# Quantised context product with residual, LayerNorm and top-two LoRA expert feed-forward

A Trainium2 kernel in raw Bass, and a series of changes to it. Each change is traced through the code, then its result is given.

The kernel handles eight tiles of 128 rows, four per batch entry, with five hand-written queues that are ordered only by semaphores. Sync loads x into `xs`, and context and base weights through the eight-slot `stage` ring; Vector and Scalar quantise x and the context into `a1` and `a2`, and TensorE forms their product in PSUM, which `sum_x1` adds to the residual in `xs`. `add_corr` adds the column part of the zero-point term, `statistics_y` and `scale_y` give the LayerNorm scales, and `make_y` writes the single buffer `y`, which TensorE transposes. `narrow` computes router logits and LoRA activations from high and low fp16 parts, `gate_tile` picks two experts, and `wide` plus `lora` accumulate the output that `sum_out` adds to `xs`. Tiles 0 and 1 are interleaved with weight preparation, and tiles 2 to 7 run in a loop on the Scalar and Vector queues; TensorE loops over tiles 2 to 6 and handles tile 7 after its loop.

## The inputs

The reference program's inputs, by name, type and shape:

~~~text
x: float32 [2, 512, 1024]
ctx_4096: float32 [2, 1024, 1024]
L0_xattn_x1_scale: float32 [1]
L0_xattn_x1_zp: float32 [1]
L0_xattn_x2_scale: float32 [1]
L0_xattn_x2_zp: float32 [1]
L0_ffn_W_base: float32 [1024, 1024]
L0_ffn_b_base: float32 [1024]
L0_ffn_W_router: float32 [8, 1024]
L0_ffn_A_stack: float32 [8, 16, 1024]
L0_ffn_B_stack: float32 [8, 1024, 16]
~~~

## The kernel

This version passes the check below.

~~~python
from contextlib import ExitStack
import concourse.bass as bass
from concourse import mybir
P = 128
ALU = mybir.AluOpType
ACT = mybir.ActivationFunctionType
AX = mybir.AxisListType
F32 = mybir.dt.float32
F32R = mybir.dt.float32r
F16 = mybir.dt.float16
BF16 = mybir.dt.bfloat16
U8 = mybir.dt.uint8
I32 = mybir.dt.int32
U32 = mybir.dt.uint32
OFFSET = 1024.0
OFFSET_PAIR = 0x64006400
MIDDLE = 128.0
EPS = 1e-5
Y_SCALE = 1024.0
W_TOP = 16384.0
FLOOR = 1e-30
EXPONENT = 0x7F800000
RSQRT_SEED = float(0x5F3759DF)
SCALING = 2.0
def xattn_ffn(nc, x, ctx_kv, quant, w_t, bias, ar_t, b_t, out):
    B, S, D = x.shape
    T = B * S // P
    K = D // P
    ER = b_t.shape[0]
    EX = 8
    RANK = ER // EX
    AR = ar_t.shape[1] // K
    H = 512
    NH = D // H
    N = B * K
    WARM_UP = 24
    KEEP_WARM = (2, 5, 3)
    RING = 8
    TB = T // B
    assert ER == P and AR == ER + EX and NH == 2 and K == RING and T == 8 and B == 2
    x_tiles = x.rearrange("b (t p) d -> (b t) p d", p=P)
    out_tiles = out.rearrange("b (t p) d -> (b t) p d", p=P)
    ctx_tiles = ctx_kv.rearrange("b (k p) n -> (b k) p n", p=P)
    w_tiles = w_t.rearrange("(k p) n -> k p n", p=P)
    with ExitStack() as stack:
        def sb(name, shape, dt):
            return stack.enter_context(nc.sbuf_tensor(name, shape, dt))
        def sem(name):
            return stack.enter_context(nc.semaphore(name))
        xs = sb("xs", [P, T, D], F32)
        stage = sb("stage", [P, RING, D], F32)
        a2 = sb("a2", [P, N, D], F16)
        a1 = sb("a1", [P, T, D], F16)
        a1_t = sb("a1_t", [P, 4, K, P], F16)
        corr = sb("corr", [P, B, D], F32)
        bias_sb = sb("bias_sb", [P, D], F32)
        b_raw = sb("b_raw", [P, D], F32)
        w_hi = sb("w_hi", [P, K, D], F16)
        w_lo = sb("w_lo", [P, K, D], F16)
        ar_raw = sb("ar_raw", [P, K, AR], F32)
        ar_hi = sb("ar_hi", [P, K, AR], F16)
        ar_lo = sb("ar_lo", [P, K, AR], F16)
        b_hi = sb("b_hi", [P, D], F32R)
        b_lo = sb("b_lo", [P, D], F32R)
        y = sb("y", [P, D], F32)
        yt_hi = sb("yt_hi", [P, 2, K, P], F16)
        yt_lo = sb("yt_lo", [P, 2, K, P], F16)
        junk = sb("junk", [P, 2, D], BF16)
        hc = sb("hc", [P, ER], F32)
        hct_hi = sb("hct_hi", [P, P], F32R)
        hct_lo = sb("hct_lo", [P, P], F32R)
        ident = sb("ident", [P, P], F32)
        ident16 = sb("ident16", [P, P], F16)
        ones16 = sb("ones16", [P, 3 * P], F16)
        ones_b = sb("ones_b", [P, P], BF16)
        diag = sb("diag", [P, 3, P], BF16)
        expert_i = sb("expert_i", [P, EX], I32)
        expert = sb("expert", [P, EX], F32)
        prm = sb("prm", [P, 4], F32)
        inv_s = sb("inv_s", [P, 4], F32)
        con = sb("con", [P, 16], F32)
        con_i = sb("con_i", [P, 1], I32)
        bny = sb("bny", [P, T, 2, 6], F32)
        mvy = sb("mvy", [P, T, 2], F32)
        mvx = sb("mvx", [P, T, 2], F32)
        bnx = sb("bnx", [P, T, 2, 6], F32)
        rsx = sb("rsx", [P, 5, T], F32)
        minus_half = sb("minus_half", [P, T], F32)
        root = sb("root", [P, 3, T], F32)
        peak = sb("peak", [P, 2 + K // 2], F32)
        top_w = sb("top_w", [P, 1], F32)
        power = sb("power", [P, 3], F32)
        scale = sb("scale", [P, 3], F32)
        root_scale = sb("root_scale", [P, 3], F32)
        ar_undo = sb("ar_undo", [P, 1], F32)
        q_scale = sb("q_scale", [P, T], F32)
        q_bias = sb("q_bias", [P, T], F32)
        rowsum = sb("rowsum", [P, T], F32)
        row_term = sb("row_term", [P, T], F32)
        y_scale = sb("y_scale", [P, T], F32)
        y_bias = sb("y_bias", [P, T], F32)
        top = sb("top", [P, 8], F32)
        top_i = sb("top_i", [P, 8], U32)
        top_f = sb("top_f", [P, 8], F32)
        gate = sb("gate", [P, 8], F32)
        c1 = sb("c1", [P, EX], F32)
        c2 = sb("c2", [P, EX], F32)
        cw = sb("cw", [P, EX], F32)
        ps = stack.enter_context(nc.psum_tensor("ps", [P, 8, H], F32))
        (s12, d1, z2c, col_scale, col_bias, row_scale, row_shift, centre_1, minus_centre, den_scale,
         w_undo, ratio) = (con[:, i:i + 1] for i in range(12))
        def s1_bank(t):
            return 2 * (t % 2) if t < TB else 6
        def a1_bank(t):
            return 4 + t % 2 if t < TB else 3
        def low_bytes(tile):
            return tile.bitcast(U8)[:, 0:2 * D:2]
        def ar_bank(t):
            return 3 if t == 1 else 2
        COLSUM_BANK = 6
        WARM_BANK = 5
        PEAK_BANK = 4
        YT_BANKS = slice(6, 8)
        OUT_BANK = [4, 0]
        LAST_PIECES = ((0, H), (H, H + H // 2), (H + H // 2, D))
        PEAKS = 2 + K // 2
        quant_in = sem("quant_in")
        x0_half = sem("x0_half")
        x_in = [sem(f"x_in{t}") for t in range(T)]
        stage_in = [sem(f"stage_in{r}") for r in range(RING)]
        ar_in, b_in, bias_in = sem("ar_in"), sem("b_in"), sem("bias_in")
        stored = sem("stored")
        ident_ready, iota_ready, ident16_ready, ones_ready = (sem(n) for n in ("ident_ready", "iota_ready",
                                                                              "ident16_ready", "ones_ready"))
        a1_filled, a1_rest_filled, a2_first_filled, a2_filled = sem("a1_filled"), sem("a1_rest_filled"), sem("a2_first_filled"), sem("a2_filled")
        consts_ready = sem("consts_ready")
        vec_step = sem("vec_step")
        x_scaled, x_measured, x_quantised = (sem(n) for n in ("x_scaled", "x_measured", "x_quantised"))
        a1_transposed, a1t_ready = sem("a1_transposed"), sem("a1t_ready")
        ctx_ready = sem("ctx_ready")
        stage1_done, x1_summed = sem("stage1_done"), sem("x1_summed")
        colsum_done, corr_ready = sem("colsum_done"), sem("corr_ready")
        x1_ready = sem("x1_ready")
        rows_summed = sem("rows_summed")
        peaks_act, diag_ready, peaks_done = sem("peaks_act"), sem("diag_ready"), sem("peaks_done")
        scale_ready, ar_hi_ready, ar_lo_ready = sem("scale_ready"), sem("ar_hi_ready"), sem("ar_lo_ready")
        w_hi_ready, w_lo_ready = sem("w_hi_ready"), sem("w_lo_ready")
        b_hi_ready, b_lo_ready = sem("b_hi_ready"), sem("b_lo_ready")
        y_measured, pool_step = sem("y_measured"), sem("pool_step")
        y_scaled, y_ready, y_transposed = sem("y_scaled"), sem("y_ready"), sem("y_transposed")
        first_half_hi, first_half_lo = sem("first_half_hi"), sem("first_half_lo")
        yt_hi_ready, yt_lo_ready = sem("yt_hi_ready"), sem("yt_lo_ready")
        ar_done = sem("ar_done")
        gate_diff, gate_exp, hc_ready = sem("gate_diff"), sem("gate_exp"), sem("hc_ready")
        hc_transposed, hct_hi_ready, hct_lo_ready = sem("hc_transposed"), sem("hct_hi_ready"), sem("hct_lo_ready")
        out_done, bias_added, out_summed = sem("out_done"), sem("bias_added"), sem("out_summed")
        def ctx_staged(n):
            return stage_in[n % RING], 16 if n < K else 48
        def w_staged(k):
            return stage_in[k], 32
        block = stack.enter_context(nc.Block())
        @block.sync
        def _(sp):
            def load_x(t):
                sp.dma_start(xs[:, t, :], x_tiles[t]).then_inc(x_in[t], 16)
            def load_ctx(n):
                if n >= K:
                    sp.wait_ge(w_lo_ready, n - K + 1)
                sp.dma_start(stage[:, n % RING, :], ctx_tiles[n]).then_inc(stage_in[n % RING], 16)
            def load_w(k):
                sp.wait_ge(ctx_ready, k + 1)
                sp.dma_start(stage[:, k, :], w_tiles[k]).then_inc(stage_in[k], 16)
            sp.dma_start(xs[:, 0, 0:H], x_tiles[0][:, 0:H]).then_inc(x0_half, 16)
            sp.dma_start(xs[:, 0, H:D], x_tiles[0][:, H:D]).then_inc(x_in[0], 16)
            for n in range(3):
                load_ctx(n)
            load_x(1)
            load_ctx(3)
            load_ctx(4)
            load_x(2)
            load_ctx(5)
            load_ctx(6)
            load_x(3)
            load_ctx(7)
            sp.dma_start(ar_raw[:, :, :].rearrange("p k c -> p (k c)"), ar_t).then_inc(ar_in, 16)
            for k in range(K):
                load_w(k)
            load_x(4)
            sp.dma_start(b_raw[:, :], b_t).then_inc(b_in, 16)
            sp.dma_start(bias_sb[:, :], bias.partition_broadcast(P)).then_inc(bias_in, 16)
            load_x(5)
            load_x(6)
            load_x(7)
            for n in range(K, N):
                load_ctx(n)
            for t in range(T - 1):
                sp.wait_ge(out_summed, t + 1)
                sp.dma_start(out_tiles[t], xs[:, t, :]).then_inc(stored, 16)
            for i, (start, end) in enumerate(LAST_PIECES):
                sp.wait_ge(out_summed, T + i)
                sp.dma_start(out_tiles[T - 1][:, start:end], xs[:, T - 1, start:end]).then_inc(stored, 16)
            sp.wait_ge(stored, 16 * (T - 1 + len(LAST_PIECES)))
        @block.gpsimd
        def _(pool):
            def fill(tile):
                return nc.gpsimd.memset(tile.rearrange("p t d -> p (t d)").bitcast(U32), OFFSET_PAIR)
            steps = [0]
            def then(ins):
                steps[0] += 1
                ins.then_inc(pool_step, 1)
                pool.wait_ge(pool_step, steps[0])
            def inverse_roots(mv, w):
                whole, guess, part = root[:, 0, w], root[:, 1, w], root[:, 2, w]
                then(nc.gpsimd.tensor_scalar(whole, mv[:, w, 1], EPS, None, ALU.add))
                then(nc.gpsimd.tensor_tensor(guess, whole, minus_half[:, w], ALU.pow))
                then(nc.gpsimd.tensor_tensor(part, whole, guess, ALU.mult))
                then(nc.gpsimd.tensor_tensor(part, part, guess, ALU.mult))
                then(nc.gpsimd.tensor_scalar(part, part, -0.5, 1.5, ALU.mult, ALU.add))
                then(nc.gpsimd.tensor_tensor(guess, guess, part, ALU.mult))
                return guess
            def scale_x(first, last):
                w = slice(first, last)
                pool.wait_ge(x_measured, last)
                inverse = inverse_roots(mvx, w)
                then(nc.gpsimd.tensor_scalar(q_scale[:, w], inverse, inv_s[:, 0:1], None, ALU.mult))
                then(nc.gpsimd.tensor_tensor(root[:, 2, w], mvx[:, w, 0], q_scale[:, w], ALU.mult))
                nc.gpsimd.tensor_scalar(q_bias[:, w], root[:, 2, w], -1.0, prm[:, 1:2], ALU.mult,
                                        ALU.add).then_inc(x_scaled, last - first)
            def scale_y(t):
                w = slice(t, t + 1)
                pool.wait_ge(y_measured, t + 1)
                inverse = inverse_roots(mvy, w)
                then(nc.gpsimd.tensor_scalar(y_scale[:, w], inverse, Y_SCALE, None, ALU.mult))
                then(nc.gpsimd.tensor_tensor(root[:, 2, w], mvy[:, w, 0], y_scale[:, w], ALU.mult))
                nc.gpsimd.tensor_scalar(y_bias[:, w], root[:, 2, w], -1.0, None, ALU.mult).then_inc(y_scaled, 1)
            def make_y(t):
                pool.wait_ge(y_scaled, t + 1)
                if t > 0:
                    pool.wait_ge(y_transposed, t)
                nc.gpsimd.tensor_scalar(y[:, :], xs[:, t, :], y_scale[:, t:t + 1], y_bias[:, t:t + 1], ALU.mult,
                                        ALU.add).then_inc(y_ready, 1)
            nc.gpsimd.memset(ident[:, :], 0.0).then_inc(ident_ready, 1)
            pool.wait_ge(ident_ready, 1)
            nc.gpsimd.affine_select(out=ident[:, :], in_=ident[:, :], compare_op=ALU.not_equal, fill=1.0,
                                    base=0, pattern=[[-1, P]], channel_multiplier=1).then_inc(ident_ready, 1)
            then(nc.gpsimd.memset(minus_half[:, :], -0.5))
            fill(a2[:, 4:8, :]).then_inc(a2_filled, 1)
            nc.gpsimd.iota(expert_i[:, :], pattern=[[1, EX]], base=0, channel_multiplier=0).then_inc(iota_ready, 1)
            fill(a1[:, 4:8, :]).then_inc(a1_rest_filled, 1)
            fill(a2[:, 8:16, :]).then_inc(a2_filled, 1)
            pool.wait_ge(consts_ready, 1)
            scale_x(1, 2)
            scale_x(2, 4)
            scale_y(0)
            make_y(0)
            scale_y(1)
            make_y(1)
            scale_y(2)
            scale_x(4, 5)
            scale_y(3)
            for t in range(2, T - 1):
                if t >= 3:
                    scale_y(t + 1)
                if t + 3 < T:
                    scale_x(t + 3, t + 4)
        @block.scalar
        def _(act):
            def quantise_ctx(n):
                if n < 4:
                    act.wait_ge(a2_first_filled, n // 2 + 1)
                elif n in (4, 8):
                    act.wait_ge(a2_filled, n // 4)
                act.wait_ge(*ctx_staged(n))
                nc.scalar.activation(low_bytes(a2[:, n, :]), stage[:, n % RING, :], ACT.Identity,
                                     bias=prm[:, 3:4], scale=inv_s[:, 2:3]).then_inc(ctx_ready, 1)
            def make_corr(b):
                act.wait_ge(colsum_done, b + 1)
                nc.scalar.activation(corr[:, b, :].rearrange("p (h n) -> p h n", h=NH),
                                     ps[:, COLSUM_BANK:COLSUM_BANK + NH, :], ACT.Identity,
                                     bias=col_bias, scale=col_scale).then_inc(corr_ready, 1)
            def sum_row(t):
                act.wait_ge(x_quantised, t + 1)
                act.wait_ge(peaks_act, PEAKS)
                if t >= 2:
                    act.wait_ge(rows_summed, t - 1)
                nc.scalar.activation(junk[:, t % 2, :], a1[:, t, :], ACT.Copy, bias=-OFFSET - MIDDLE,
                                     accum_out=rowsum[:, t:t + 1]).then_inc(rows_summed, 1)
            def peaks_ar():
                act.wait_ge(ar_in, 16)
                nc.scalar.activation(junk[:, 0, :].rearrange("p (k c) -> p k c", k=K), ar_raw[:, :, 0:ER], ACT.Abs,
                                     accum_out=peak[:, 0:1]).then_inc(peaks_act, 1)
                nc.scalar.activation(junk[:, 1, 0:K * EX].rearrange("p (k c) -> p k c", k=K), ar_raw[:, :, ER:AR],
                                     ACT.Abs, accum_out=peak[:, 1:2]).then_inc(peaks_act, 1)
            def peak_of_two_w(i):
                act.wait_ge(*w_staged(2 * i))
                act.wait_ge(*w_staged(2 * i + 1))
                act.wait_ge(peaks_act, i + 2)
                nc.scalar.activation(junk[:, :, :], stage[:, 2 * i:2 * i + 2, :], ACT.Abs,
                                     accum_out=peak[:, 2 + i:3 + i]).then_inc(peaks_act, 1)
            def split_ar():
                act.wait_ge(scale_ready, 1)
                for cols, i in ((slice(0, ER), 0), (slice(ER, AR), 1)):
                    nc.scalar.activation(ar_hi[:, :, cols], ar_raw[:, :, cols], ACT.Identity,
                                         scale=scale[:, i:i + 1]).then_inc(ar_hi_ready, 1)
            def split_w(k):
                act.wait_ge(scale_ready, 1)
                nc.scalar.activation(w_hi[:, k, :], stage[:, k, :], ACT.Identity,
                                     scale=scale[:, 2:3]).then_inc(w_hi_ready, 1)
            def split_b():
                act.wait_ge(b_in, 16)
                nc.scalar.activation(b_hi[:, :], b_raw[:, :], ACT.Copy).then_inc(b_hi_ready, 1)
            def make_y(t):
                act.wait_ge(y_scaled, t + 1)
                act.wait_ge(y_transposed, t)
                nc.scalar.activation(y[:, :], xs[:, t, :], ACT.Identity, bias=y_bias[:, t:t + 1],
                                     scale=y_scale[:, t:t + 1]).then_inc(y_ready, 1)
            def split_first_yt():
                act.wait_ge(y_transposed, 1)
                for h, ready in ((0, first_half_hi), (1, yt_hi_ready)):
                    nc.scalar.activation(yt_hi[:, 0, h * K // 2:(h + 1) * K // 2, :].rearrange("p k c -> p (k c)"),
                                         ps[:, YT_BANKS.start + h, :], ACT.Copy).then_inc(ready, 1)
            def split_yt(t):
                act.wait_ge(y_transposed, t + 1)
                nc.scalar.activation(yt_hi[:, t % 2, :, :].rearrange("p (h k) c -> p h (k c)", h=2),
                                     ps[:, YT_BANKS, :], ACT.Copy).then_inc(yt_hi_ready, 1)
            def gate_weight(t):
                act.wait_ge(gate_diff, t + 1)
                nc.scalar.activation(gate[:, 1:2], gate[:, 0:1], ACT.Exp, scale=ar_undo[:, 0:1]).then_inc(gate_exp, 1)
            def split_hct(t):
                act.wait_ge(hc_transposed, t + 1)
                nc.scalar.activation(hct_hi[:, :], ps[:, ar_bank(t), 0:P], ACT.Copy).then_inc(hct_hi_ready, 1)
            act.dma_start(prm[:, :], quant.partition_broadcast(P)).then_inc(quant_in, 16)
            act.wait_ge(ones_ready, 1)
            nc.scalar.activation(gate[:, 0:1], ones16[:, 0:1], ACT.Copy)
            act.wait_ge(quant_in, 16)
            act.wait_ge(consts_ready, 1)
            for n in range(K):
                quantise_ctx(n)
            peaks_ar()
            act.wait_ge(consts_ready, 2)
            make_corr(0)
            for i in range(K // 2):
                peak_of_two_w(i)
            split_first_yt()
            for k in range(K):
                split_w(k)
            split_yt(1)
            split_ar()
            split_b()
            for n in range(K, K + 6):
                quantise_ctx(n)
            gate_weight(0)
            for n in range(K + 6, N):
                quantise_ctx(n)
            split_hct(0)
            make_y(2)
            gate_weight(1)
            sum_row(0)
            split_yt(2)
            split_hct(1)
            make_corr(1)
            sum_row(1)
            for t in range(2, T):
                gate_weight(t)
                if t + 1 < T:
                    make_y(t + 1)
                sum_row(t)
                split_hct(t)
                if t + 1 < T:
                    split_yt(t + 1)
        @block.vector
        def _(dve):
            steps = [0]
            def then(ins):
                steps[0] += 1
                ins.then_inc(vec_step, 1)
                dve.wait_ge(vec_step, steps[0])
            def add_corr(t):
                dve.wait_ge(x1_summed, t + 1)
                dve.wait_ge(corr_ready, t // TB + 1)
                nc.vector.tensor_tensor(xs[:, t, :], xs[:, t, :], corr[:, t // TB, :], ALU.add).then_inc(x1_ready, 1)
                dve.wait_ge(x1_ready, t + 1)
            def statistics_y(t):
                nc.vector.bn_stats(bny[:, t, 0, :], xs[:, t, 0:H])
                then(nc.vector.bn_stats(bny[:, t, 1, :], xs[:, t, H:D]))
                nc.vector.bn_aggr(mvy[:, t, :], bny[:, t, :, :].rearrange("p a b -> p (a b)")).then_inc(y_measured, 1)
            def statistics_x(t):
                dve.wait_ge(x0_half if t == 0 else x_in[t], 16)
                nc.vector.bn_stats(bnx[:, t, 0, :], xs[:, t, 0:H])
                dve.wait_ge(x_in[t], 16)
                then(nc.vector.bn_stats(bnx[:, t, 1, :], xs[:, t, H:D]))
                nc.vector.bn_aggr(mvx[:, t, :], bnx[:, t, :, :].rearrange("p a b -> p (a b)")).then_inc(x_measured, 1)
            def scale_first_x():
                w = slice(0, 1)
                half, whole, product = rsx[:, 0, w], rsx[:, 1, w], rsx[:, 4, w]
                dve.wait_ge(x_measured, 1)
                mean, var = mvx[:, w, 0], mvx[:, w, 1]
                nc.vector.tensor_scalar(half, var, EPS, 0.5, ALU.add, ALU.mult)
                then(nc.vector.tensor_scalar(whole, var, EPS, None, ALU.add))
                then(nc.vector.tensor_scalar(rsx[:, 2, w].bitcast(I32), whole.bitcast(I32), -0.5, RSQRT_SEED,
                                             ALU.mult, ALU.add))
                for i in range(3):
                    old, new = rsx[:, 2 + i % 2, w], rsx[:, 3 - i % 2, w]
                    then(nc.vector.tensor_tensor(product, half, old, ALU.mult))
                    then(nc.vector.tensor_tensor(product, product, old, ALU.mult))
                    then(nc.vector.scalar_tensor_tensor(out=new, in0=product, scalar=-1.5, in1=old,
                                                        op0=ALU.add, op1=ALU.mult))
                nc.vector.tensor_scalar(q_scale[:, w], new, -1.0, inv_s[:, 0:1], ALU.mult, ALU.mult)
                then(nc.vector.tensor_tensor(product, mean, new, ALU.mult))
                nc.vector.tensor_scalar(q_bias[:, w], product, inv_s[:, 0:1], prm[:, 1:2], ALU.mult,
                                        ALU.add).then_inc(x_scaled, 1)
            def quantise_x(t):
                if t == 4:
                    dve.wait_ge(a1_rest_filled, 1)
                dve.wait_ge(x_scaled, t + 1)
                nc.vector.tensor_scalar(low_bytes(a1[:, t, :]), xs[:, t, :], q_scale[:, t:t + 1],
                                        q_bias[:, t:t + 1], ALU.mult, ALU.add).then_inc(x_quantised, 1)
            def take_a1t(t):
                dve.wait_ge(a1_transposed, t + 1)
                if t >= 4:
                    dve.wait_ge(stage1_done, t - 3)
                nc.vector.tensor_scalar(a1_t[:, t % 4, :, :].rearrange("p k c -> p (k c)"),
                                        ps[:, a1_bank(t), :].bitcast(F16), minus_centre, None,
                                        ALU.add).then_inc(a1t_ready, 1)
            def sum_x1(t):
                dve.wait_ge(stage1_done, t + 1)
                dve.wait_ge(x_quantised, t + 1)
                nc.vector.scalar_tensor_tensor(
                    out=xs[:, t, :].rearrange("p (h n) -> p h n", h=NH),
                    in0=ps[:, s1_bank(t):s1_bank(t) + 2, :], scalar=s12,
                    in1=xs[:, t, :].rearrange("p (h n) -> p h n", h=NH),
                    op0=ALU.mult, op1=ALU.add).then_inc(x1_summed, 1)
            def spread_peaks():
                dve.wait_ge(peaks_act, PEAKS)
                then(nc.vector.tensor_reduce(top_w[:, :], peak[:, 2:PEAKS], AX.X, ALU.max))
                for i, peaks in enumerate((peak[:, 0:1], peak[:, 1:2], top_w[:, :])):
                    nc.vector.tensor_scalar(diag[:, i, :], ident16[:, :], peaks, None, ALU.mult).then_inc(diag_ready, 1)
            def make_scales():
                dve.wait_ge(peaks_done, 1)
                then(nc.vector.tensor_reduce(power[:, :], ps[:, PEAK_BANK, 0:3 * P].rearrange("p (g n) -> p g n", g=3),
                                             AX.X, ALU.max))
                then(nc.vector.tensor_scalar(power[:, :], power[:, :], FLOOR, None, ALU.max))
                then(nc.vector.tensor_scalar(power[:, :].bitcast(I32), power[:, :].bitcast(I32), EXPONENT, None,
                                             ALU.bitwise_and))
                then(nc.vector.reciprocal(root_scale[:, :], power[:, :]))
                nc.vector.tensor_scalar(scale[:, :], root_scale[:, :], W_TOP, None, ALU.mult).then_inc(scale_ready, 1)
                nc.vector.tensor_scalar(ar_undo[:, :], power[:, 1:2], 1.0 / (W_TOP * Y_SCALE), None, ALU.mult)
                then(nc.vector.tensor_scalar(ratio, root_scale[:, 0:1], 1.0 / SCALING, None, ALU.mult))
                nc.vector.tensor_scalar(w_undo, power[:, 2:3], 1.0 / (W_TOP * Y_SCALE), None, ALU.mult)
                then(nc.vector.tensor_scalar(den_scale, power[:, 2:3], ratio, None, ALU.mult))
            def split_ar():
                dve.wait_ge(ar_hi_ready, 2)
                for cols, i in ((slice(0, ER), 0), (slice(ER, AR), 1)):
                    nc.vector.scalar_tensor_tensor(out=ar_lo[:, :, cols], in0=ar_raw[:, :, cols],
                                                   scalar=scale[:, i:i + 1], in1=ar_hi[:, :, cols],
                                                   op0=ALU.mult, op1=ALU.subtract).then_inc(ar_lo_ready, 1)
            def split_w(k):
                dve.wait_ge(w_hi_ready, k + 1)
                nc.vector.scalar_tensor_tensor(out=w_lo[:, k, :], in0=stage[:, k, :], scalar=scale[:, 2:3],
                                               in1=w_hi[:, k, :], op0=ALU.mult,
                                               op1=ALU.subtract).then_inc(w_lo_ready, 1)
            def split_b():
                dve.wait_ge(b_hi_ready, 1)
                nc.vector.tensor_tensor(b_lo[:, :], b_raw[:, :], b_hi[:, :].bitcast(F32),
                                        ALU.subtract).then_inc(b_lo_ready, 1)
            def split_first_yt():
                for h, hi_ready, lo_ready in ((0, first_half_hi, first_half_lo), (1, yt_hi_ready, yt_lo_ready)):
                    part = (slice(None), 0, slice(h * K // 2, (h + 1) * K // 2))
                    dve.wait_ge(hi_ready, 1)
                    nc.vector.tensor_tensor(yt_lo[part].rearrange("p k c -> p (k c)"), ps[:, YT_BANKS.start + h, :],
                                            yt_hi[part].rearrange("p k c -> p (k c)"),
                                            ALU.subtract).then_inc(lo_ready, 1)
            def split_yt(t):
                def halves(a):
                    return a.rearrange("p (h k) c -> p h (k c)", h=2)
                dve.wait_ge(yt_hi_ready, t + 1)
                nc.vector.tensor_tensor(halves(yt_lo[:, t % 2, :, :]), ps[:, YT_BANKS, :],
                                        halves(yt_hi[:, t % 2, :, :]), ALU.subtract).then_inc(yt_lo_ready, 1)
            def gate_tile(t):
                logits = ps[:, ar_bank(t), ER:AR]
                dve.wait_ge(ar_done, t + 1)
                then(nc.vector.max(top[:, :], logits))
                nc.vector.tensor_scalar(gate[:, 0:1], top[:, 1:2], top[:, 0:1], None,
                                        ALU.subtract).then_inc(gate_diff, 1)
                then(nc.vector.max_index(top_i[:, :], top[:, :], logits))
                then(nc.vector.tensor_copy(top_f[:, :], top_i[:, :]))
                dve.wait_ge(gate_exp, t + 1)
                then(nc.vector.tensor_scalar(gate[:, 2:3], gate[:, 1:2], 1.0, den_scale, ALU.add, ALU.mult))
                then(nc.vector.reciprocal(gate[:, 3:4], gate[:, 2:3]))
                nc.vector.tensor_scalar(c1[:, :], expert[:, :], top_f[:, 0:1], gate[:, 3:4], ALU.is_equal, ALU.mult)
                then(nc.vector.tensor_scalar(gate[:, 4:5], gate[:, 1:2], gate[:, 3:4], None, ALU.mult))
                then(nc.vector.tensor_scalar(c2[:, :], expert[:, :], top_f[:, 1:2], gate[:, 4:5],
                                             ALU.is_equal, ALU.mult))
                then(nc.vector.tensor_tensor(cw[:, :], c1[:, :], c2[:, :], ALU.add))
                if t > 0:
                    dve.wait_ge(hc_transposed, t)
                nc.vector.tensor_tensor(hc[:, :].rearrange("p (e r) -> p e r", e=EX),
                                        ps[:, ar_bank(t), 0:ER].rearrange("p (e r) -> p e r", e=EX),
                                        cw[:, :].unsqueeze(2).to_broadcast([P, EX, RANK]),
                                        ALU.mult).then_inc(hc_ready, 1)
            def split_hct(t):
                dve.wait_ge(hct_hi_ready, t + 1)
                nc.vector.tensor_tensor(hct_lo[:, :], ps[:, ar_bank(t), 0:P], hct_hi[:, :].bitcast(F32),
                                        ALU.subtract).then_inc(hct_lo_ready, 1)
            def add_bias(t):
                dve.wait_ge(rows_summed, t + 1)
                then(nc.vector.tensor_scalar(row_term[:, t:t + 1], rowsum[:, t:t + 1], row_shift, row_scale,
                                             ALU.add, ALU.mult))
                dve.wait_ge(y_ready, t + 1)
                dve.wait_ge(bias_in, 16)
                nc.vector.scalar_tensor_tensor(out=xs[:, t, :], in0=xs[:, t, :], scalar=row_term[:, t:t + 1],
                                               in1=bias_sb[:, :], op0=ALU.add, op1=ALU.add).then_inc(bias_added, 1)
            def sum_out(t):
                dve.wait_ge(out_done, t + 1)
                dve.wait_ge(bias_added, t + 1)
                nc.vector.scalar_tensor_tensor(
                    out=xs[:, t, :].rearrange("p (h n) -> p h n", n=H),
                    in0=ps[:, OUT_BANK[t % 2]:OUT_BANK[t % 2] + NH, :], scalar=w_undo,
                    in1=xs[:, t, :].rearrange("p (h n) -> p h n", n=H),
                    op0=ALU.mult, op1=ALU.add).then_inc(out_summed, 1)
            nc.vector.memset(ones16[:, :], 1.0).then_inc(ones_ready, 1)
            nc.vector.memset(ones_b[:, :], 1.0).then_inc(ones_ready, 1)
            nc.vector.memset(a2[:, 0:2, :].rearrange("p t d -> p (t d)").bitcast(U32),
                             OFFSET_PAIR).then_inc(a2_first_filled, 1)
            dve.wait_ge(ident_ready, 2)
            nc.vector.tensor_copy(ident16[:, :], ident[:, :]).then_inc(ident16_ready, 1)
            for tile, first, filled in ((a1, 0, a1_filled), (a2, 2, a2_first_filled), (a1, 2, a1_filled)):
                nc.vector.memset(tile[:, first:first + 2, :].rearrange("p t d -> p (t d)").bitcast(U32),
                                 OFFSET_PAIR).then_inc(filled, 1)
            dve.wait_ge(quant_in, 16)
            nc.vector.reciprocal(inv_s[:, 0:1], prm[:, 0:1])
            nc.vector.reciprocal(inv_s[:, 2:3], prm[:, 2:3]).then_inc(consts_ready, 1)
            nc.vector.tensor_scalar(s12, prm[:, 0:1], prm[:, 2:3], None, ALU.mult)
            nc.vector.tensor_scalar(z2c, prm[:, 3:4], OFFSET, None, ALU.add)
            then(nc.vector.tensor_scalar(centre_1, prm[:, 1:2], 0.0, 255.0, ALU.max, ALU.min))
            then(nc.vector.tensor_copy(con_i[:, :], centre_1))
            then(nc.vector.tensor_copy(centre_1, con_i[:, :]))
            nc.vector.tensor_scalar(minus_centre, centre_1, OFFSET, -1.0, ALU.add, ALU.mult)
            nc.vector.tensor_scalar(d1, centre_1, prm[:, 1:2], None, ALU.subtract)
            nc.vector.tensor_scalar(row_shift, centre_1, MIDDLE, -float(D), ALU.subtract, ALU.mult)
            then(nc.vector.tensor_scalar(row_scale, z2c, s12, -1.0, ALU.mult, ALU.mult))
            then(nc.vector.tensor_scalar(col_scale, d1, s12, None, ALU.mult))
            nc.vector.tensor_scalar(col_bias, col_scale, z2c, -float(D), ALU.mult, ALU.mult).then_inc(consts_ready, 1)
            dve.wait_ge(a1_filled, 2)
            statistics_x(0)
            scale_first_x()
            quantise_x(0)
            statistics_x(1)
            take_a1t(0)
            statistics_x(2)
            quantise_x(1)
            statistics_x(3)
            take_a1t(1)
            dve.wait_ge(iota_ready, 1)
            nc.vector.tensor_copy(expert[:, :], expert_i[:, :])
            sum_x1(0)
            quantise_x(2)
            take_a1t(2)
            add_corr(0)
            statistics_y(0)
            quantise_x(3)
            sum_x1(1)
            take_a1t(3)
            sum_x1(2)
            spread_peaks()
            make_scales()
            split_first_yt()
            add_corr(1)
            statistics_y(1)
            sum_x1(3)
            for k in range(4):
                split_w(k)
            split_yt(1)
            split_ar()
            for k in range(4, K):
                split_w(k)
            add_corr(2)
            statistics_y(2)
            gate_tile(0)
            split_b()
            statistics_x(4)
            split_hct(0)
            add_corr(3)
            statistics_y(3)
            gate_tile(1)
            quantise_x(4)
            split_yt(2)
            split_hct(1)
            add_bias(0)
            sum_out(0)
            add_bias(1)
            for t in range(2, T):
                gate_tile(t)
                if t + 2 < T:
                    take_a1t(t + 2)
                sum_out(t - 1)
                if t + 3 < T:
                    statistics_x(t + 3)
                if t + 2 < T:
                    sum_x1(t + 2)
                split_hct(t)
                add_bias(t)
                if t + 3 < T:
                    quantise_x(t + 3)
                if t + 1 < T:
                    split_yt(t + 1)
                if t + 2 < T:
                    add_corr(t + 2)
                    statistics_y(t + 2)
            last = T - 1
            dve.wait_ge(bias_added, T)
            for start, end in LAST_PIECES:
                dve.wait_ge(out_done, T + start // H)
                nc.vector.scalar_tensor_tensor(
                    out=xs[:, last, start:end],
                    in0=ps[:, OUT_BANK[1] + start // H, start % H:start % H + end - start],
                    scalar=w_undo, in1=xs[:, last, start:end],
                    op0=ALU.mult, op1=ALU.add).then_inc(out_summed, 1)
        @block.tensor
        def _(pe):
            def keep_warm(n):
                for _ in range(n):
                    nc.tensor.matmul(ps[:, WARM_BANK, 0:3 * P], ones16[:, 0:P], ones16[:, :], start=True, stop=True)
            def transpose_a1(t):
                pe.wait_ge(x_quantised, t + 1)
                if t == TB:
                    pe.wait_ge(x1_summed, TB)
                elif t >= 2:
                    pe.wait_ge(a1t_ready, t - 1 if t < TB else t)
                bank = ps[:, a1_bank(t), :].bitcast(F16)
                for k in range(K):
                    last = nc.tensor.transpose(bank[:, k * P:(k + 1) * P], a1[:, t, k * P:(k + 1) * P], ident16[:, :])
                last.then_inc(a1_transposed, 1)
            def column_sums(b, k):
                pe.wait_ge(ctx_ready, b * K + k + 1)
                for h in range(NH):
                    last = nc.tensor.matmul(ps[:, COLSUM_BANK + h, :], ones16[:, 0:P],
                                            a2[:, b * K + k, h * H:(h + 1) * H], start=k == 0, stop=k == K - 1)
                if k == K - 1:
                    last.then_inc(colsum_done, 1)
            def product(t, k):
                n = t // TB * K + k
                pe.wait_ge(ctx_ready, n + 1)
                for h in range(NH):
                    last = nc.tensor.matmul(ps[:, s1_bank(t) + h, :], a1_t[:, t % 4, k, :],
                                            a2[:, n, h * H:(h + 1) * H], start=k == 0, stop=k == K - 1)
                if k == K - 1:
                    last.then_inc(stage1_done, 1)
            def late_product(t):
                pe.wait_ge(a1t_ready, t + 1)
                pe.wait_ge(corr_ready, 2)
                for k in range(K):
                    product(t, k)
            def transpose_y(t):
                pe.wait_ge(y_ready, t + 1)
                bank = YT_BANKS.start
                for k in range(K):
                    last = nc.tensor.transpose(ps[:, bank + k // 4, (k % 4) * P:(k % 4 + 1) * P],
                                               y[:, k * P:(k + 1) * P], ident[:, :])
                last.then_inc(y_transposed, 1)
            def transpose_hc(t):
                pe.wait_ge(hc_ready, t + 1)
                nc.tensor.transpose(ps[:, ar_bank(t), 0:P], hc[:, :], ident[:, :]).then_inc(hc_transposed, 1)
            def narrow(t):
                dst = ps[:, ar_bank(t), 0:AR]
                p = t % 2
                for k in range(K):
                    nc.tensor.matmul(dst, yt_hi[:, p, k, :], ar_hi[:, k, :], start=k == 0, stop=False)
                    nc.tensor.matmul(dst, yt_hi[:, p, k, :], ar_lo[:, k, :], start=False, stop=False)
                    last = nc.tensor.matmul(dst, yt_lo[:, p, k, :], ar_hi[:, k, :], start=False, stop=k == K - 1)
                last.then_inc(ar_done, 1)
            def lora(t, halves=range(NH), stop=False):
                pe.wait_ge(hct_lo_ready, t + 1)
                for part, rhs in ((hct_hi, b_hi), (hct_hi, b_lo), (hct_lo, b_hi)):
                    for h in halves:
                        ins = nc.tensor.matmul(ps[:, OUT_BANK[t % 2] + h, :], part[:, :], rhs[:, h * H:(h + 1) * H],
                                               start=False, stop=stop and part is hct_lo)
                if stop:
                    ins.then_inc(out_done, 1)
            def wide(t, k, stop, halves=range(NH), parts=(0, 1, 2)):
                p = t % 2
                hi, lo = yt_hi[:, p, k, :], yt_lo[:, p, k, :]
                every = ((hi, w_hi), (hi, w_lo), (lo, w_hi))
                for i in parts:
                    part, rhs = every[i]
                    for h in halves:
                        ins = nc.tensor.matmul(ps[:, OUT_BANK[p] + h, :], part, rhs[:, k, h * H:(h + 1) * H],
                                               start=k == 0 and i == 0, stop=stop and i == 2)
                if stop:
                    ins.then_inc(out_done, 1)
            pe.wait_ge(ones_ready, 2)
            for _ in range(WARM_UP):
                nc.tensor.matmul(ps[:, COLSUM_BANK, 0:3 * P], ones16[:, 0:P], ones16[:, :], start=True, stop=True)
            column_sums(0, 0)
            keep_warm(KEEP_WARM[0])
            column_sums(0, 1)
            keep_warm(KEEP_WARM[1])
            pe.wait_ge(ident16_ready, 1)
            transpose_a1(0)
            column_sums(0, 2)
            keep_warm(KEEP_WARM[2])
            for t in range(TB):
                pe.wait_ge(a1t_ready, t + 1)
                if t >= 2:
                    pe.wait_ge(x1_summed, t - 1)
                for k in range(K):
                    if t == TB - 1 and k == 3:
                        pe.wait_ge(diag_ready, 3)
                        nc.tensor.matmul(ps[:, PEAK_BANK, 0:3 * P], ones_b[:, :],
                                         diag[:, :, :].rearrange("p g n -> p (g n)"),
                                         start=True, stop=True).then_inc(peaks_done, 1)
                    product(t, k)
                    if t == 0 and k >= 3:
                        column_sums(0, k)
                    if t + 1 < TB and k == 4:
                        transpose_a1(t + 1)
                    if t == TB - 1 and k == 4:
                        transpose_y(0)
            for k in range(K):
                pe.wait_ge(w_hi_ready, k + 1)
                if k == 0:
                    pe.wait_ge(first_half_lo, 1)
                if k == K // 2:
                    pe.wait_ge(yt_lo_ready, 1)
                wide(0, k, False, parts=(0, 2))
            transpose_y(1)
            pe.wait_ge(x1_summed, TB)
            pe.wait_ge(yt_lo_ready, 2)
            for k in range(K):
                wide(1, k, False, parts=(0, 2))
            pe.wait_ge(ar_lo_ready, 2)
            narrow(0)
            for k in range(K):
                pe.wait_ge(w_lo_ready, k + 1)
                wide(0, k, False, parts=(1,))
            narrow(1)
            transpose_hc(0)
            for k in range(K):
                wide(1, k, False, parts=(1,))
                if k == 4:
                    pe.wait_ge(b_lo_ready, 1)
                    lora(0, stop=True)
                if k == 6:
                    transpose_y(2)
            transpose_hc(1)
            pe.wait_ge(yt_lo_ready, 3)
            for k in range(K):
                column_sums(1, k)
            lora(1, stop=True)
            for t in range(2, T - 1):
                pe.wait_ge(yt_lo_ready, t + 1)
                narrow(t)
                pe.wait_ge(out_summed, t - 1)
                for k in range(K):
                    wide(t, k, k == K - 1)
                    if k == 0 and t + 2 < T:
                        transpose_a1(t + 2)
                    if k == 2 and t + 2 < T:
                        late_product(t + 2)
                    if k == 3:
                        transpose_hc(t)
                    if k == 4:
                        if t + 2 < T:
                            pe.wait_ge(x1_summed, t + 3)
                        transpose_y(t + 1)
                    if k == 5:
                        lora(t)
            last = T - 1
            pe.wait_ge(yt_lo_ready, T)
            narrow(last)
            pe.wait_ge(out_summed, last - 1)
            for h in range(NH):
                for k in range(K):
                    wide(last, k, False, [h])
                    if h == 0 and k == 5:
                        transpose_hc(last)
                lora(last, [h], stop=True)
def kernel(x, ctx_4096, L0_xattn_x1_scale, L0_xattn_x1_zp, L0_xattn_x2_scale, L0_xattn_x2_zp,
           L0_ffn_W_base, L0_ffn_b_base, L0_ffn_W_router, L0_ffn_A_stack, L0_ffn_B_stack):
    import numpy as np
    import concourse.bacc as bacc
    from concourse.bass_utils import run_bass_kernel_spmd as run
    D = x.shape[-1]
    experts, rank, _ = L0_ffn_A_stack.shape
    ar = np.concatenate([np.reshape(L0_ffn_A_stack, (experts * rank, D)), np.asarray(L0_ffn_W_router)])
    ar = np.transpose(np.reshape(ar.T, (D // P, P, experts * rank + experts)), (1, 0, 2))
    arrays = {
        "x": x, "ctx_kv": ctx_4096,
        "quant": np.concatenate([np.reshape(v, (1,)) for v in (L0_xattn_x1_scale, L0_xattn_x1_zp,
                                                               L0_xattn_x2_scale, L0_xattn_x2_zp)]),
        "w_t": np.transpose(L0_ffn_W_base), "bias": L0_ffn_b_base,
        "ar_t": np.reshape(ar, (P, -1)),
        "b_t": np.reshape(np.transpose(L0_ffn_B_stack, (0, 2, 1)), (experts * rank, D)),
    }
    arrays = {name: np.ascontiguousarray(a) for name, a in arrays.items()}
    nc = bacc.Bacc("TRN2", target_bir_lowering=False, num_devices=1)
    args = {name: nc.dram_tensor(f"in_{name}", a.shape, mybir.dt.from_np(a.dtype), kind="ExternalInput").ap()
            for name, a in arrays.items()}
    args["out"] = nc.dram_tensor("out_dram", x.shape, F32, kind="ExternalOutput").ap()
    xattn_ffn(nc, **args)
    result = run(nc, [{f"in_{name}": a for name, a in arrays.items()}], core_ids=[0])
    return result.results[0]["out_dram"]
~~~

## The check

Each version is built for the chip and then run in the instruction-level simulator with its race detector on. The run must end, and the outputs must be finite and agree with the reference within bounds. A version can fail by a data race (a PSUM bank conflict among them), a semaphore race, a deadlock, NaN or inf, wrong values, a read of memory that it has not written, or a refusal by the build. The simulator fills memory that was never written with NaN and refuses most reads of bytes that still belong to an earlier tile.

## Change 1, to the kernel above

~~~diff
--- before.py
+++ after.py
@@ -140,7 +140,7 @@
         ctx_ready = sem("ctx_ready")
         stage1_done, x1_summed = sem("stage1_done"), sem("x1_summed")
         colsum_done, corr_ready = sem("colsum_done"), sem("corr_ready")
-        x1_ready = sem("x1_ready")
+        x1_ready, x1_pool_ready = sem("x1_ready"), sem("x1_pool_ready")
         rows_summed = sem("rows_summed")
         peaks_act, diag_ready, peaks_done = sem("peaks_act"), sem("diag_ready"), sem("peaks_done")
         scale_ready, ar_hi_ready, ar_lo_ready = sem("scale_ready"), sem("ar_hi_ready"), sem("ar_lo_ready")
@@ -239,6 +239,19 @@
                     pool.wait_ge(y_transposed, t)
                 nc.gpsimd.tensor_scalar(y[:, :], xs[:, t, :], y_scale[:, t:t + 1], y_bias[:, t:t + 1], ALU.mult,
                                         ALU.add).then_inc(y_ready, 1)
+            def add_corr(t):
+                pool.wait_ge(x1_summed, t + 1)
+                pool.wait_ge(corr_ready, t // TB + 1)
+                nc.gpsimd.tensor_tensor(xs[:, t, :], xs[:, t, :], corr[:, t // TB, :],
+                                        ALU.add).then_inc(x1_pool_ready, 1)
+            def add_bias(t):
+                pool.wait_ge(rows_summed, t + 1)
+                then(nc.gpsimd.tensor_scalar(row_term[:, t:t + 1], rowsum[:, t:t + 1], row_shift, row_scale,
+                                             ALU.add, ALU.mult))
+                pool.wait_ge(y_ready, t + 1)
+                pool.wait_ge(bias_in, 16)
+                then(nc.gpsimd.tensor_scalar(xs[:, t, :], xs[:, t, :], 1.0, row_term[:, t:t + 1], ALU.mult, ALU.add))
+                nc.gpsimd.tensor_tensor(xs[:, t, :], xs[:, t, :], bias_sb[:, :], ALU.add).then_inc(bias_added, 1)
             nc.gpsimd.memset(ident[:, :], 0.0).then_inc(ident_ready, 1)
             pool.wait_ge(ident_ready, 1)
             nc.gpsimd.affine_select(out=ident[:, :], in_=ident[:, :], compare_op=ALU.not_equal, fill=1.0,
@@ -255,14 +268,21 @@
             make_y(0)
             scale_y(1)
             make_y(1)
+            add_corr(2)
+            add_corr(3)
             scale_y(2)
+            add_bias(0)
             scale_x(4, 5)
             scale_y(3)
-            for t in range(2, T - 1):
-                if t >= 3:
+            add_bias(1)
+            for t in range(2, T):
+                if 3 <= t < T - 1:
                     scale_y(t + 1)
+                add_bias(t)
                 if t + 3 < T:
                     scale_x(t + 3, t + 4)
+                if t + 2 < T:
+                    add_corr(t + 2)
         @block.scalar
         def _(act):
             def quantise_ctx(n):
@@ -502,14 +522,6 @@
                 dve.wait_ge(hct_hi_ready, t + 1)
                 nc.vector.tensor_tensor(hct_lo[:, :], ps[:, ar_bank(t), 0:P], hct_hi[:, :].bitcast(F32),
                                         ALU.subtract).then_inc(hct_lo_ready, 1)
-            def add_bias(t):
-                dve.wait_ge(rows_summed, t + 1)
-                then(nc.vector.tensor_scalar(row_term[:, t:t + 1], rowsum[:, t:t + 1], row_shift, row_scale,
-                                             ALU.add, ALU.mult))
-                dve.wait_ge(y_ready, t + 1)
-                dve.wait_ge(bias_in, 16)
-                nc.vector.scalar_tensor_tensor(out=xs[:, t, :], in0=xs[:, t, :], scalar=row_term[:, t:t + 1],
-                                               in1=bias_sb[:, :], op0=ALU.add, op1=ALU.add).then_inc(bias_added, 1)
             def sum_out(t):
                 dve.wait_ge(out_done, t + 1)
                 dve.wait_ge(bias_added, t + 1)
@@ -574,21 +586,17 @@
             split_ar()
             for k in range(4, K):
                 split_w(k)
-            add_corr(2)
             statistics_y(2)
             gate_tile(0)
             split_b()
             statistics_x(4)
             split_hct(0)
-            add_corr(3)
             statistics_y(3)
             gate_tile(1)
             quantise_x(4)
             split_yt(2)
             split_hct(1)
-            add_bias(0)
             sum_out(0)
-            add_bias(1)
             for t in range(2, T):
                 gate_tile(t)
                 if t + 2 < T:
@@ -599,13 +607,11 @@
                 if t + 2 < T:
                     sum_x1(t + 2)
                 split_hct(t)
-                add_bias(t)
                 if t + 3 < T:
                     quantise_x(t + 3)
                 if t + 1 < T:
                     split_yt(t + 1)
                 if t + 2 < T:
-                    add_corr(t + 2)
                     statistics_y(t + 2)
             last = T - 1
             dve.wait_ge(bias_added, T)
~~~

The change moves `add_bias` for all tiles and `add_corr` for tiles 2 and up from the Vector queue to the Pool queue, where `add_corr` increments a new semaphore, `x1_pool_ready`. Two things are to be checked: whether Pool's order of `add_corr`, `add_bias`, `scale_x` and `scale_y` closes no cycle of waits, and whether `statistics_y` for those tiles reads `xs` only after Pool's `add_corr` has completed.

Pool's `add_corr(2)` and `add_corr(3)` wait for `x1_summed` 3 and 4, from `sum_x1(2)` and `sum_x1(3)`, which Vector issues before `statistics_y(2)`. `add_bias(0)` needs `sum_row(0)`, behind Scalar's `make_y(2)`; the `scale_y(2)` that feeds it is ahead on Pool. `scale_x(4, 5)` is ahead of `add_bias(1)`, whose `sum_row(1)` depends on `quantise_x(4)`. In the loop `scale_y(t + 1)` precedes `add_bias(t)`, while `statistics_x(t + 3)` and `sum_x1(t + 2)` stand behind `sum_out(t - 1)`, which needs `add_bias(t - 1)`, earlier on Pool. No circle closes.

`statistics_y(2)` opens with `nc.vector.bn_stats(bny[:, t, 0, :], xs[:, t, 0:H])`. Before it Vector runs `split_yt(1)`, `split_ar()` and `split_w(4)` to `split_w(7)`. Their waits reach furthest into Pool through `yt_hi_ready` 2, `y_transposed` 2 and `y_ready` 2, which is `make_y(1)`.

Pool's write of `xs[:, 2, :]` in `add_corr(2)` is the instruction after `make_y(1)`. Its completion is signalled by `x1_pool_ready`, which no wait on Vector's path names. `bn_stats` can therefore read tile 2 while Pool is still rewriting it.

Verdict: it fails with a data race.

Result: the version failed with a data race.

~~~text
RaceCondition: Single-core race (core 0)
READ(xs) without proper synchronization with prior op WRITE(xs) which is Pool instruction #51, but this READ is only synchronized with Pool instructions through #50.
Prior Instruction I-218 :  PL TensorTensor wait:S[corr_ready]>=1 out=[dt.float32@xs_set+2048:[[8192, 128], [1, 1024]]] in=[dt.float32@xs_set+2048:[[8192, 128], [1, 1024]], dt.float32@corr_set:[[2048, 128], [1, 1024]]] op=AluOpType.add  update:S[x1_pool_ready]++1
Current Instruction I-840 : DVE BNStats out=[dt.float32@bny_set+24:[[96, 128], [1, 6]]] in=[dt.float32@xs_set+2048:[[8192, 128], [1, 512]]] 
  Fi
~~~

## Change 2, to the kernel above

~~~diff
--- before.py
+++ after.py
@@ -140,7 +140,7 @@
         ctx_ready = sem("ctx_ready")
         stage1_done, x1_summed = sem("stage1_done"), sem("x1_summed")
         colsum_done, corr_ready = sem("colsum_done"), sem("corr_ready")
-        x1_ready = sem("x1_ready")
+        x1_ready, x1_pool_ready = sem("x1_ready"), sem("x1_pool_ready")
         rows_summed = sem("rows_summed")
         peaks_act, diag_ready, peaks_done = sem("peaks_act"), sem("diag_ready"), sem("peaks_done")
         scale_ready, ar_hi_ready, ar_lo_ready = sem("scale_ready"), sem("ar_hi_ready"), sem("ar_lo_ready")
@@ -239,6 +239,19 @@
                     pool.wait_ge(y_transposed, t)
                 nc.gpsimd.tensor_scalar(y[:, :], xs[:, t, :], y_scale[:, t:t + 1], y_bias[:, t:t + 1], ALU.mult,
                                         ALU.add).then_inc(y_ready, 1)
+            def add_corr(t):
+                pool.wait_ge(x1_summed, t + 1)
+                pool.wait_ge(corr_ready, t // TB + 1)
+                nc.gpsimd.tensor_tensor(xs[:, t, :], xs[:, t, :], corr[:, t // TB, :],
+                                        ALU.add).then_inc(x1_pool_ready, 1)
+            def add_bias(t):
+                pool.wait_ge(rows_summed, t + 1)
+                then(nc.gpsimd.tensor_scalar(row_term[:, t:t + 1], rowsum[:, t:t + 1], row_shift, row_scale,
+                                             ALU.add, ALU.mult))
+                pool.wait_ge(y_ready, t + 1)
+                pool.wait_ge(bias_in, 16)
+                then(nc.gpsimd.tensor_scalar(xs[:, t, :], xs[:, t, :], 1.0, row_term[:, t:t + 1], ALU.mult, ALU.add))
+                nc.gpsimd.tensor_tensor(xs[:, t, :], xs[:, t, :], bias_sb[:, :], ALU.add).then_inc(bias_added, 1)
             nc.gpsimd.memset(ident[:, :], 0.0).then_inc(ident_ready, 1)
             pool.wait_ge(ident_ready, 1)
             nc.gpsimd.affine_select(out=ident[:, :], in_=ident[:, :], compare_op=ALU.not_equal, fill=1.0,
@@ -255,14 +268,21 @@
             make_y(0)
             scale_y(1)
             make_y(1)
+            add_corr(2)
+            add_corr(3)
             scale_y(2)
+            add_bias(0)
             scale_x(4, 5)
             scale_y(3)
-            for t in range(2, T - 1):
-                if t >= 3:
+            add_bias(1)
+            for t in range(2, T):
+                if 3 <= t < T - 1:
                     scale_y(t + 1)
+                add_bias(t)
                 if t + 3 < T:
                     scale_x(t + 3, t + 4)
+                if t + 2 < T:
+                    add_corr(t + 2)
         @block.scalar
         def _(act):
             def quantise_ctx(n):
@@ -377,10 +397,12 @@
                 dve.wait_ge(vec_step, steps[0])
             def add_corr(t):
                 dve.wait_ge(x1_summed, t + 1)
-                dve.wait_ge(corr_ready, t // TB + 1)
-                nc.vector.tensor_tensor(xs[:, t, :], xs[:, t, :], corr[:, t // TB, :], ALU.add).then_inc(x1_ready, 1)
+                dve.wait_ge(corr_ready, 1)
+                nc.vector.tensor_tensor(xs[:, t, :], xs[:, t, :], corr[:, 0, :], ALU.add).then_inc(x1_ready, 1)
                 dve.wait_ge(x1_ready, t + 1)
             def statistics_y(t):
+                if t >= 2:
+                    dve.wait_ge(x1_pool_ready, t - 1)
                 nc.vector.bn_stats(bny[:, t, 0, :], xs[:, t, 0:H])
                 then(nc.vector.bn_stats(bny[:, t, 1, :], xs[:, t, H:D]))
                 nc.vector.bn_aggr(mvy[:, t, :], bny[:, t, :, :].rearrange("p a b -> p (a b)")).then_inc(y_measured, 1)
@@ -502,14 +524,6 @@
                 dve.wait_ge(hct_hi_ready, t + 1)
                 nc.vector.tensor_tensor(hct_lo[:, :], ps[:, ar_bank(t), 0:P], hct_hi[:, :].bitcast(F32),
                                         ALU.subtract).then_inc(hct_lo_ready, 1)
-            def add_bias(t):
-                dve.wait_ge(rows_summed, t + 1)
-                then(nc.vector.tensor_scalar(row_term[:, t:t + 1], rowsum[:, t:t + 1], row_shift, row_scale,
-                                             ALU.add, ALU.mult))
-                dve.wait_ge(y_ready, t + 1)
-                dve.wait_ge(bias_in, 16)
-                nc.vector.scalar_tensor_tensor(out=xs[:, t, :], in0=xs[:, t, :], scalar=row_term[:, t:t + 1],
-                                               in1=bias_sb[:, :], op0=ALU.add, op1=ALU.add).then_inc(bias_added, 1)
             def sum_out(t):
                 dve.wait_ge(out_done, t + 1)
                 dve.wait_ge(bias_added, t + 1)
@@ -574,21 +588,17 @@
             split_ar()
             for k in range(4, K):
                 split_w(k)
-            add_corr(2)
             statistics_y(2)
             gate_tile(0)
             split_b()
             statistics_x(4)
             split_hct(0)
-            add_corr(3)
             statistics_y(3)
             gate_tile(1)
             quantise_x(4)
             split_yt(2)
             split_hct(1)
-            add_bias(0)
             sum_out(0)
-            add_bias(1)
             for t in range(2, T):
                 gate_tile(t)
                 if t + 2 < T:
@@ -599,13 +609,11 @@
                 if t + 2 < T:
                     sum_x1(t + 2)
                 split_hct(t)
-                add_bias(t)
                 if t + 3 < T:
                     quantise_x(t + 3)
                 if t + 1 < T:
                     split_yt(t + 1)
                 if t + 2 < T:
-                    add_corr(t + 2)
                     statistics_y(t + 2)
             last = T - 1
             dve.wait_ge(bias_added, T)
~~~

The change moves `add_bias`, and `add_corr` for tiles 2 and up, to the Pool queue, and makes `statistics_y` wait on the new `x1_pool_ready` for those tiles. Two things are to be checked: whether the count `t - 1` on `x1_pool_ready` covers Pool's write of `xs[:, t, :]`, and whether Pool's new order of `add_corr`, `add_bias`, `scale_x` and `scale_y` closes no cycle of waits.

Pool calls `add_corr` for tiles 2 and 3, then for `t + 2` with `t` from 2 to 5, so tiles 2 to 7 in order, one increment each. Tile t's write is increment `t - 1`. The Trainium skill's GPSIMD Engine Reference lets an instruction complete only when all eight cores have finished, and each core takes instructions in turn, so the count `t - 1` covers that write. Tiles 0 and 1 stay with Vector's `add_corr`, whose `x1_ready` wait remains.

`add_corr(2)` and `add_corr(3)` need `sum_x1(2)` and `sum_x1(3)`, both ahead of `statistics_y(2)` on Vector. `add_bias(0)` needs `sum_row(0)`, behind `make_y(2)` and `gate_weight(1)`; these rest on `scale_y(2)` and `add_corr(3)`, already issued by Pool. `add_bias(1)` needs `make_corr(1)`, which rests on `quantise_x(4)` and so on `scale_x(4, 5)`, also ahead.

In pass `t`, `add_bias(t)` needs `make_y(t + 1)`, fed by the earlier `scale_y(t + 1)`. `statistics_x(t + 3)` and `sum_x1(t + 2)` follow `sum_out(t - 1)`, which needs `add_bias(t - 1)`, and `statistics_y(t + 1)`, which needs `add_corr(t + 1)`; both are earlier on Pool. Every wait points backwards on Pool.

Verdict: it passes the check.

Result: the version passed the check.

## Change 3, to the kernel above

~~~diff
--- before.py
+++ after.py
@@ -345,21 +345,24 @@
             for k in range(K):
                 split_w(k)
             split_yt(1)
+            peaks_ar()
+            quantise_ctx(K)
             split_ar()
             split_b()
-            for n in range(K, K + 6):
+            for n in range(K + 1, K + 5):
                 quantise_ctx(n)
+            sum_row(0)
+            quantise_ctx(K + 5)
             gate_weight(0)
             for n in range(K + 6, N):
                 quantise_ctx(n)
+            make_y(2)
             split_hct(0)
-            make_y(2)
+            split_yt(2)
             gate_weight(1)
-            sum_row(0)
-            split_yt(2)
+            sum_row(1)
             split_hct(1)
             make_corr(1)
-            sum_row(1)
             for t in range(2, T):
                 gate_weight(t)
                 if t + 1 < T:
@@ -380,10 +383,18 @@
                 dve.wait_ge(corr_ready, t // TB + 1)
                 nc.vector.tensor_tensor(xs[:, t, :], xs[:, t, :], corr[:, t // TB, :], ALU.add).then_inc(x1_ready, 1)
                 dve.wait_ge(x1_ready, t + 1)
-            def statistics_y(t):
+            def first_half_y(t):
                 nc.vector.bn_stats(bny[:, t, 0, :], xs[:, t, 0:H])
+            def second_half_y(t):
                 then(nc.vector.bn_stats(bny[:, t, 1, :], xs[:, t, H:D]))
                 nc.vector.bn_aggr(mvy[:, t, :], bny[:, t, :, :].rearrange("p a b -> p (a b)")).then_inc(y_measured, 1)
+            def make_first_y():
+                dve.wait_ge(y_scaled, 1)
+                nc.vector.tensor_scalar(y[:, :], xs[:, 0, :], y_scale[:, 0:1], y_bias[:, 0:1], ALU.mult,
+                                        ALU.add).then_inc(y_ready, 1)
+            def statistics_y(t):
+                first_half_y(t)
+                second_half_y(t)
             def statistics_x(t):
                 dve.wait_ge(x0_half if t == 0 else x_in[t], 16)
                 nc.vector.bn_stats(bnx[:, t, 0, :], xs[:, t, 0:H])
~~~

The change reorders the Scalar queue, adding a `peaks_ar()` call after `split_yt(1)` and moving `sum_row`, `make_y(2)` and `split_yt(2)`, and it splits `statistics_y` into helpers and defines `make_first_y`. Two things are to be checked: whether the Scalar queue's new order closes no cycle of waits with the other queues, and whether every write of `junk` by `peaks_ar` is complete before `sum_row(0)` writes it.

`quantise_ctx(K)` needs `load_ctx(8)`, which waits for `w_lo_ready` 1; Vector's `split_w(0)` gives it ahead of Vector's own `split_ar()`. `quantise_ctx(12)` needs count 5, from `split_w(4)`, behind the `ar_hi_ready` 2 that Scalar's `split_ar()` has issued. `make_y(2)` needs `scale_y(2)`, fed by `statistics_y(2)` ahead of `gate_tile(0)`. `split_yt(2)` needs `transpose_y(2)`, which TensorE issues after `lora(0, stop=True)` and before `transpose_hc(1)`; Scalar has done `split_hct(0)` by then, so `gate_weight(1)` may follow. No circle closes.

The second `peaks_ar()` raises `peaks_act` from 6 to 8, so the wait for `PEAKS`, 6, in `sum_row(0)` misses its writes of `junk`. The Trainium skill's PSUM page calls Scalar's queue strict FIFO, so `ar_hi_ready` 2 from the following `split_ar()` comes after them. That count leads through `split_w(4)` and `load_ctx(12)` to the wait in `quantise_ctx(12)`, which Scalar passes before `sum_row(0)`.

Overwriting `peak` is also safe: `split_w(0)` waited for `scale_ready`, set after `spread_peaks` had read it.

Verdict: it passes the check.

Result: the version passed the check.

## Change 4, to the kernel above

~~~diff
--- before.py
+++ after.py
@@ -182,9 +182,9 @@
             load_ctx(6)
             load_x(3)
             load_ctx(7)
-            sp.dma_start(ar_raw[:, :, :].rearrange("p k c -> p (k c)"), ar_t).then_inc(ar_in, 16)
             for k in range(K):
                 load_w(k)
+            sp.dma_start(ar_raw[:, :, :].rearrange("p k c -> p (k c)"), ar_t).then_inc(ar_in, 16)
             load_x(4)
             sp.dma_start(b_raw[:, :], b_t).then_inc(b_in, 16)
             sp.dma_start(bias_sb[:, :], bias.partition_broadcast(P)).then_inc(bias_in, 16)
@@ -209,6 +209,14 @@
                 steps[0] += 1
                 ins.then_inc(pool_step, 1)
                 pool.wait_ge(pool_step, steps[0])
+            def inverse_root(mv, t):
+                w = slice(t, t + 1)
+                whole, guess, part = root[:, 0, w], root[:, 1, w], root[:, 2, w]
+                then(nc.gpsimd.tensor_scalar(whole, mv[:, w, 1], EPS, None, ALU.add))
+                then(nc.gpsimd.tensor_tensor(guess, whole, minus_half[:, w], ALU.pow))
+                then(nc.gpsimd.tensor_scalar(part, whole, guess, guess, ALU.mult, ALU.mult))
+                then(nc.gpsimd.tensor_scalar(part, part, -0.5, 1.5, ALU.mult, ALU.add))
+                return guess, part
             def inverse_roots(mv, w):
                 whole, guess, part = root[:, 0, w], root[:, 1, w], root[:, 2, w]
                 then(nc.gpsimd.tensor_scalar(whole, mv[:, w, 1], EPS, None, ALU.add))
~~~

The change issues the load of `ar_raw` after the `load_w` loop instead of before it, and defines a function `inverse_root` in the Pool block. Two things are to be checked: whether every `ctx_ready` count that `load_w` waits for is reached before the Scalar queue waits on `ar_in`, and whether Pool's `steps` count still matches the increments of `pool_step`.

`load_w(k)` begins with `sp.wait_ge(ctx_ready, k + 1)`, so Sync passes the loop once `ctx_ready` is 8. Scalar issues `quantise_ctx(0)` to `quantise_ctx(7)` before `peaks_ar()`, each adding 1. Their inputs are `load_ctx(0)` to `load_ctx(7)`, ahead of the loop on Sync, together with `a2_first_filled`, `a2_filled` and `consts_ready` 1, whose producers run without `ar_in`. Count 8 is therefore reached before Scalar's `act.wait_ge(ar_in, 16)`, and the load is then issued. Sync's next blocking wait, `w_lo_ready` in `load_ctx(8)`, comes after that load.

Every reader stays behind the data. `peaks_ar()` waits for `ar_in` 16, Scalar's `split_ar()` comes later in the same queue, and Vector's `split_ar()` waits for `ar_hi_ready` 2.

On Pool, `steps[0] += 1` and `ins.then_inc(pool_step, 1)` execute together in each call of `then`. `scale_x` and `scale_y` call `inverse_roots(mvx, w)` and `inverse_roots(mvy, w)`; the four `then` lines of `inverse_root` sit in a body that is only defined. Each `pool_step` wait still equals the increments issued.

Verdict: it passes the check.

Result: the version passed the check.
